# A change to a kernel

A Trainium2 kernel in raw Bass. Each change is traced through the code before it is run; then its result is given, and at the end why.

## The inputs

From the reference program:

~~~python
kernel_name = 'mk_lm_tower_d1_tok_ids1024_r4_4e2a29'
~~~

The reference program's inputs, by name, type and shape:

~~~text
x: int32 [4, 512]
L0_tok_weight: float32 [256, 50257]
L0_tok_bias: float32 [256]
L0_attn_x_r: float32 [1, 1, 256]
L0_attn_x_w: float32 [1, 1, 256]
L0_attn_x_k: float32 [1, 1, 256]
L0_attn_x_v: float32 [1, 1, 256]
L0_attn_x_a: float32 [1, 1, 256]
L0_attn_x_g: float32 [1, 1, 256]
L0_attn_w0: float32 [1, 1, 256]
L0_attn_w1: float32 [256, 64]
L0_attn_w2: float32 [64, 256]
L0_attn_a0: float32 [1, 1, 256]
L0_attn_a1: float32 [256, 64]
L0_attn_a2: float32 [64, 256]
L0_attn_v0: float32 [1, 1, 256]
L0_attn_v1: float32 [256, 32]
L0_attn_v2: float32 [32, 256]
L0_attn_g1: float32 [256, 128]
L0_attn_g2: float32 [128, 256]
L0_attn_k_k: float32 [1, 1, 256]
L0_attn_k_a: float32 [1, 1, 256]
L0_attn_r_k: float32 [4, 64]
L0_attn_Wr: float32 [256, 256]
L0_attn_Wk: float32 [256, 256]
L0_attn_Wv: float32 [256, 256]
L0_attn_Wo: float32 [256, 256]
L0_attn_ln_w: float32 [256]
L0_attn_ln_b: float32 [256]
L0_ffn_w_red: float32 [256, 16]
L0_ffn_wg: float32 [8, 16]
L0_ffn_W1: float32 [8, 256, 512]
L0_ffn_b1: float32 [8, 512]
L0_ffn_W2: float32 [8, 512, 256]
L0_ffn_b2: float32 [8, 256]
~~~

## The kernel

This version passes the check below. Parts that the changes do not touch are left out, as marked.

~~~python
import functools
from contextlib import ExitStack
import concourse.bass as bass
from concourse import mybir
F32 = mybir.dt.float32
U32 = mybir.dt.uint32
ALU = mybir.AluOpType
ACT = mybir.ActivationFunctionType
AX = mybir.AxisListType
B, T, C = 4, 512, 256
H, HS = 4, 64
L = 32
TILES = T // L
CH = 2
SLABS = TILES // CH
BLK = CH * B
NT = BLK * L
UN = CH * H
GR = 2 * H
SL = CH * L
E, HID, G = 8, 512, 16
# ... lines 22 to 24 left out
WB, XB = 4, 8
ROUTE = """scan_t more start tiles end base passed start2 place place2 place3 place_int slot_int slot base_no of_tile owner owner2 esum score spare""".split()
SORTED = TILES + E - 1
# ... lines 28 to 38 stand in the diff
          ("before", 128), ("tile_rows", TILES), ("tile_no", SORTED), ("slots", 128), ("row_no", TILES), ("spare_no", SORTED), ("mixes", 2 * len(MIXES)), ("headed", 2 * len(HEADED)), ("r_k_of", H),
          ("ln_rows", 2 * C)]
def routed(step):
    return ROUTE.index(step) + 1
# ... lines 43 to 52 stand in the diff
        def sem(name):
            return ctx.enter_context(nc.semaphore(name))
        at = [0]
        WORDS = 52000
        arena = ctx.enter_context(nc.sbuf_tensor("arena", [128, WORDS], F32))
        def carve(*dims):
            n = 1
            for d in dims:
                n *= d
            flat = arena[:, at[0]:at[0] + n]
            at[0] += n
            assert at[0] <= WORDS, at[0]
            if len(dims) == 1:
                return flat
            names = "abcdef"[:len(dims)]
            return flat.rearrange(f"p ({' '.join(names)}) -> p {' '.join(names)}",
                                  **{k: d for k, d in zip(names[:-1], dims[:-1])})
        res = xn2 = carve(TILES, C)
        cst = {}
# ... lines 72 to 79 left out
        stats = carve(CH, 6)
        stats2 = carve(TILES, 6)
        moments, moments2 = carve(CH, 2), carve(TILES, 2)
        stdev, rstd = carve(CH), carve(CH)
        stdev2, rstd2, less_mean2 = carve(TILES), carve(TILES), carve(TILES)
# ... lines 85 to 87 left out
        ident = cst["ident"]
        shared = at[0]
        bias_rows = carve(C)
        w_sb = {k: carve(2, C) for k in "rkvo"}
        w1_sb, a1_sb, v1_sb, g1_sb = carve(2, 64), carve(2, 64), carve(2, 32), carve(2, 128)
        w2_sb, a2_sb, v2_sb, g2_sb = carve(C), carve(C), carve(C), carve(C)
        xn = carve(CH, C)
        xT = carve(2, CH + 1, B * L)
        xx = carve(2, NT).rearrange("p a (b t) -> p a b t", b=BLK)
# ... lines 97 to 99 left out
        invp, kP, bP = (carve(GR * SL) for _ in range(3))
        prod = [carve(2, B, SL + 1) for _ in range(2)]
        ar = [carve(2, CH, B, 2 * L) for _ in range(2)]
        state = carve(B, 2, HS)
        v, v2nd, vgate, sig_w, gate, rtv = (carve(CH, C) for _ in range(6))
        vsum, rt = carve(UN), carve(UN)
        vc, gw, qg = ([carve(CH, C) for _ in range(2)] for _ in range(3))
        n_b, m_k = ([carve(UN, 2 * L) for _ in range(2)] for _ in range(2))
        k_tok, b_tok = ([carve(UN, HS) for _ in range(2)] for _ in range(2))
        tu = [carve(2, UN, L) for _ in range(2)]
        y_t = carve(UN, L)
        w_s, sa = carve(C), carve(C)
        ysq, yn, z = carve(CH, C), carve(CH, C), carve(CH, C)
# ... lines 113 to 119 stand in the diff
        wg_sb, wgn, wgsq, wgT, wgs = carve(G), carve(G), carve(G), carve(E), carve(3)
        logits, ex, onehot = carve(TILES, E), carve(TILES, E), carve(TILES, E)
        ones_sb, keep_e = carve(128), carve(E * TILES)
        top, topf = carve(TILES, E), carve(TILES)
# ... lines 124 to 140 left out
        o_b, o_s = ([carve(C) for _ in range(2)] for _ in range(2))
        ps = ctx.enter_context(nc.psum_tensor("ps", [128, 8, 512], F32))
        names = """wg_sum wg_inv fold_ps fold_ok route_ps top_ok route consts_in bias_in wk_in wr_in weights_in ids_in rows_in0 rows_in1 rows_in zeroed m_half w_half s_half biased res_ok stats1_ok
        mom1_ok sd1_ok rstd1_ok lessm_ok xn_ok xT_ps xT_carry xT_ok xx_ok mix_ok k_ps kk_ok sq_ok r_ps v_ps v_ok lv_ps lv_ok
        vd_ok lwa_ps la_ok vga_ps a_ok t1_ok vg_ok vs_ok v2_ok wup_ps sig_ok lg_ps g_ps g_ok cum_ps invp_ok nrm_ps nmax_ok
# ... lines 146 to 152 stand in the diff
        s = {n: sem(n) for n in names}
        block = ctx.enter_context(nc.Block())
        def after(engine, name, n, most=None):
            if n > 0:
                engine.wait_ge(s[name], n if most is None else min(n, most))
        def quarter(b):
            return slice(L * b, L * b + L)
        def half(e):
            return slice(HS * e, HS * e + HS)
# ... lines 162 to 167 left out
        def flat(x):
            return x.rearrange("p a b -> p (a b)")
        def per_unit(x):
            return x.rearrange("p c (h i) -> p (c h) i", h=H)
        @block.sync
# ... lines 173 to 178 stand in the diff
            for dst, src in ((v1_sb, v1), (w1_sb, w1), (a1_sb, a1), (g1_sb, g1)):
                sp.dma_start(dst, src[:, :, :]).then_inc(s["weights_in"], 16)
            for dst, src, rows in ((w2_sb, w2, 65), (a2_sb, a2, 128), (v2_sb, v2, 33), (g2_sb, g2, 128)):
                sp.dma_start(dst[0:rows, :], src[:, :]).then_inc(s["weights_in"], 16)
# ... lines 183 to 190 stand in the diff
                sp.dma_start(of[:, :, 1, :], res[:, i * CH:(i + 1) * CH, :]).then_inc(s["res_kept"], 16)
                sp.wait_ge(s["xn2_ok"], i + 1)
                sp.dma_start(of[:, :, 0, :], xn2[:, i * CH:(i + 1) * CH, :]).then_inc(s["xn2_kept"], 16)
            keep(0)
            for e in range(E):
                sp.dma_start(W2_sb[:, e * HC * C:(e + 1) * HC * C], W2[e]).then_inc(s["w2_in"], 16)
            sp.dma_start(b2_sb, b2[:, :]).then_inc(s["b2_in"], 16)
            for i in range(1, SLABS):
                keep(i)
            def load_w(q):
                if q >= WB:
                    sp.wait_ge(s["pre_ok"], q - WB + 1)
                e = sp.value_load(owner[0:1, q:q + 1], min_val=0, max_val=E - 1)
                sp.dma_start(W1_s[q % WB], W1[bass.ds(e, 1)].rearrange("e p x -> (e p) x")).then_inc(s[f"w1_in{q % WB}"], 16)
            sp.wait_ge(s["owner_u"], 1)
# ... lines 206 to 208 left out
        def _(pool):
# ... lines 210 to 218 left out
            def emit(step, i):
                n, par = i + 1, i % 2
                if step == "F.stats":
                    pool.wait_ge(s["biased"], n)
                    rows = res[:, i * CH:(i + 1) * CH, :]
                    P.tensor_tensor(rows, rows, bias_rows.unsqueeze(1).broadcast_to([128, CH, C]), ALU.add).then_inc(s["res_ok"], 1)
# ... lines 225 to 227 left out
                elif step == "P.vga":
                    pool.wait_ge(s["vg_ok"], n)
                    pool.wait_ge(s["vd_ok"], n)
                    P.tensor_tensor(v2nd, v2nd, vgate, ALU.mult).then_inc(s["vs_ok"], 1)
                    pool.wait_ge(s["vs_ok"], n)
                    P.tensor_tensor(v2nd, v2nd, v, ALU.add).then_inc(s["v2_ok"], 1)
                elif step == "P.g":
                    P.tensor_tensor(gw[par], gate, ln_w.unsqueeze(1).broadcast_to([128, CH, C]), ALU.mult)
                elif step == "P.vc":
                    pool.wait_ge(s["vmean_ok"], n)
                    P.tensor_tensor(per_unit(vc[par]), per_unit(v2nd), vmean.unsqueeze(2).broadcast_to([128, UN, HS]), ALU.subtract).then_inc(s["vc_ok"], 1)
                elif step == "P.q":
                    pool.wait_ge(s["rt_ok"], n)
                    P.tensor_tensor(per_unit(rtv), per_unit(v2nd), rt.unsqueeze(2).broadcast_to([128, UN, HS]), ALU.mult).then_inc(s["rtv_ok"], 1)
                    pool.wait_ge(s["rtv_ok"], n)
# ... lines 243 to 250 stand in the diff
                    P.tensor_tensor(z, yn, qg[par], ALU.add).then_inc(s["z_ok"], 1)
            for step, i in turns():
                emit(step, i)
# ... lines 254 to 258 left out
            pool.wait_ge(s["xn2_kept"], 16 * SLABS)
# ... lines 260 to 272 left out
        def _(act):
# ... lines 274 to 277 left out
            def emit(step, i):
                n, par = i + 1, i % 2
                if step == "F.rstd":
# ... lines 281 to 286 stand in the diff
                    for c in range(CH):
                        last = A.activation(xn[:, c, :], xn[:, c, :], ACT.Identity, scale=rstd[:, c:c + 1], bias=less_mean[:, c:c + 1])
                    last.then_inc(s["xn_ok"], 1)
                elif step == "F.xT":
                    after(act, "mix_ok", 6 * i)
                    A.copy(xT[:, :, 0, :], xT[:, :, CH, :]).then_inc(s["xT_carry"], 1)
                    act.wait_ge(s["xT_carry"], n)
                    act.wait_ge(s["xT_ps"], n)
                    A.copy(xT[:, :, 1:CH + 1, :], ps[:, 0, :].rearrange("p (a c t) -> p a c t", a=2, c=CH)).then_inc(s["xT_ok"], 1)
# ... lines 296 to 304 left out
                elif step == "P.r":
                    act.wait_ge(s["r_ps"], n)
                    A.copy(r, ps[:, 2, :])
                elif step == "P.v":
                    A.preload_act_table_set("sigmoid_and_others")
                    act.wait_ge(s["v_ps"], n)
                    A.copy(flat(v), ps[:, 3, :]).then_inc(s["v_ok"], 1)
# ... lines 312 to 317 stand in the diff
                    A.copy(low_a[64:128, :], ps[64:128, 1, 0:NT]).then_inc(s["la_ok"], 1)
                elif step == "P.vga":
                    act.wait_ge(s["vga_ps"], n)
# ... lines 321 to 327 left out
                    A.activation(flat(vgate), ps[:, 2, :], ACT.Sigmoid).then_inc(s["vg_ok"], 1)
                elif step == "P.wup":
                    act.wait_ge(s["wup_ps"], n)
                    A.activation(flat(sig_w), ps[:, 3, :], ACT.Sigmoid).then_inc(s["sig_ok"], 1)
# ... lines 332 to 335 left out
                elif step == "P.g":
                    act.wait_ge(s["g_ps"], n)
                    A.copy(flat(gate), ps[:, 0, :]).then_inc(s["g_ok"], 1)
                elif step == "P.decay":
# ... lines 340 to 344 left out
                    A.activation(invp, ps[:, 2, :], ACT.Exp, scale=-DECAY).then_inc(s["invp_ok"], 1)
                elif step == "P.norm":
# ... lines 347 to 349 left out
                    A.activation(inv, inv, ACT.Ln, scale=float(2 ** LIFT), bias=lifted_least).then_inc(s["lnk_ok"], 1)
                    act.wait_ge(s["lnk_ok"], n)
                    A.activation(inv, inv, ACT.Exp, scale=-0.5, bias=lift)
                elif step == "P.rt":
                    act.wait_ge(s["rt_ps"], n)
                    after(act, "rtv_ok", i)
                    A.copy(rt, ps[:, 1, 0:UN]).then_inc(s["rt_ok"], 1)
                elif step == "P.tokk":
                    act.wait_ge(s["tokk_ps"], n)
                    A.copy(flat(k_tok[par]), ps[:, 0, :]).then_inc(s["tokk_ok"], 1)
                elif step == "P.tokb":
                    act.wait_ge(s["tokb_ps"], n)
                    A.copy(flat(b_tok[par]), ps[:, 1, :]).then_inc(s["tokb_ok"], 1)
                elif step == "Q.W0":
                    act.wait_ge(s["w_ps"], 2 * i + 1)
                    A.copy(w_s, ps[:, 4, 0:C]).then_inc(s["w_ok"], 1)
                elif step == "Q.A0":
                    act.wait_ge(s["sa_ps"], 2 * i + 1)
                    A.copy(sa, ps[:, 4, C:2 * C]).then_inc(s["sa_ok"], 1)
                elif step == "Q.W1":
                    act.wait_ge(s["w_ps"], 2 * i + 2)
                    A.copy(w_s, ps[:, 4, 0:C]).then_inc(s["w_ok"], 1)
                elif step == "Q.A1":
                    act.wait_ge(s["sa_ps"], 2 * i + 2)
                    A.copy(sa, ps[:, 4, C:2 * C]).then_inc(s["sa_ok"], 1)
                elif step == "O.sq":
                    act.wait_ge(s["y_ps"], 2 * i + 2)
                    A.activation(flat(ysq), ps[:, 5, :], ACT.Square).then_inc(s["ysq_ok"], 1)
                elif step == "O.red":
                    act.wait_ge(s["yvar_ok"], n)
                    A.activation(yrs, yvar, ACT.Ln, scale=1.0 / HS, bias=eps_gn).then_inc(s["lny_ok"], 1)
                    act.wait_ge(s["lny_ok"], n)
                    A.activation(yrs, yrs, ACT.Exp, scale=-0.5).then_inc(s["yrs_ok"], 1)
                elif step == "N.rs":
                    rows = slice(i * CH, (i + 1) * CH)
                    act.wait_ge(s["mom2_ok"], n)
                    A.activation(stdev2[:, rows], moments2[:, rows, 1], ACT.Ln, bias=eps_ln).then_inc(s["sd2_ok"], 1)
                    act.wait_ge(s["sd2_ok"], n)
                    A.activation(rstd2[:, rows], stdev2[:, rows], ACT.Exp, scale=-0.5).then_inc(s["rstd2_ok"], 1)
                elif step == "N.xn":
                    act.wait_ge(s["lessm2_ok"], n)
                    act.wait_ge(s["res_kept"], 16 * n)
# ... lines 392 to 419 stand in the diff
                b = q % 2
                act.wait_ge(s["xsT_ps"], q + 1)
                if q >= 2:
                    act.wait_ge(s["h_ps"], q - 1)
                nc.scalar.copy(x_sT[b], ps[:, b, 0:256].rearrange("p (a t) -> p a t", a=2)).then_inc(s["xsT_ok"], 1)
# ... lines 425 to 436 left out
        def _(dve):
# ... lines 438 to 440 left out
            V.memset(keep_e, 1.0).then_inc(s["ffn_set"], 1)
            dve.wait_ge(s["ffn_set"], 1)
            V.memset(keep_e.rearrange("p (e t) -> p e t", t=TILES)[:, :, 0:1], 0.0).then_inc(s["ffn_set"], 1)
# ... lines 444 to 468 left out
            def emit(step, i):
# ... lines 470 to 529 left out
                elif step == "P.masks":
# ... lines 531 to 538 left out
                    V.tensor_tensor(t_0, t_0, cst["eye"].unsqueeze(1).broadcast_to([128, UN, L]), ALU.add).then_inc(s["t0_ok"], 1)
                    dve.wait_ge(s["t0_ok"], 2 * i + 2)
                    V.transpose(flat(u_0), flat(t_0)).then_inc(s["u_ok"], 1)
                elif step == "Q.X0":
                    dve.wait_ge(s["x_ps"], 4 * i + 1)
                    V.tensor_tensor(y_t, ps[:, 4, 0:UN * L].rearrange("p (u t) -> p u t", u=UN),
                                    cst["low"][:, 0 * L:1 * L].unsqueeze(1).broadcast_to([128, UN, L]), ALU.mult).then_inc(s["x_ok"], 1)
                elif step == "Q.T0":
                    dve.wait_ge(s["t_ps"], 4 * i + 1)
                    V.tensor_tensor(flat(t_m), ps[:, 6, 0:UN * L], flat(t_m), ALU.add).then_inc(s["t_ok"], 1)
                    dve.wait_ge(s["t_ok"], 4 * i + 1)
                    V.transpose(flat(u_m), flat(t_m)).then_inc(s["u_ok"], 1)
                elif step == "Q.X1":
                    dve.wait_ge(s["x_ps"], 4 * i + 2)
                    V.tensor_tensor(y_t, ps[:, 4, 0:UN * L].rearrange("p (u t) -> p u t", u=UN),
                                    cst["low"][:, 1 * L:2 * L].unsqueeze(1).broadcast_to([128, UN, L]), ALU.mult).then_inc(s["x_ok"], 1)
                elif step == "Q.T1":
                    dve.wait_ge(s["t_ps"], 4 * i + 2)
                    V.tensor_tensor(flat(t_m), ps[:, 6, 0:UN * L], flat(t_m), ALU.add).then_inc(s["t_ok"], 1)
                    dve.wait_ge(s["t_ok"], 4 * i + 2)
                    V.transpose(flat(u_m), flat(t_m)).then_inc(s["u_ok"], 1)
                elif step == "Q.X2":
                    dve.wait_ge(s["x_ps"], 4 * i + 3)
                    V.tensor_tensor(y_t, ps[:, 4, 0:UN * L].rearrange("p (u t) -> p u t", u=UN),
                                    cst["low"][:, 2 * L:3 * L].unsqueeze(1).broadcast_to([128, UN, L]), ALU.mult).then_inc(s["x_ok"], 1)
                elif step == "Q.T2":
                    dve.wait_ge(s["t_ps"], 4 * i + 3)
                    V.tensor_tensor(flat(t_m), ps[:, 6, 0:UN * L], flat(t_m), ALU.add).then_inc(s["t_ok"], 1)
                    dve.wait_ge(s["t_ok"], 4 * i + 3)
                    V.transpose(flat(u_m), flat(t_m)).then_inc(s["u_ok"], 1)
                elif step == "Q.X3":
                    dve.wait_ge(s["x_ps"], 4 * i + 4)
                    V.tensor_tensor(y_t, ps[:, 4, 0:UN * L].rearrange("p (u t) -> p u t", u=UN),
                                    cst["low"][:, 3 * L:4 * L].unsqueeze(1).broadcast_to([128, UN, L]), ALU.mult).then_inc(s["x_ok"], 1)
                elif step == "Q.T3":
                    dve.wait_ge(s["t_ps"], 4 * i + 4)
                    V.tensor_tensor(flat(t_m), ps[:, 6, 0:UN * L], flat(t_m), ALU.add).then_inc(s["t_ok"], 1)
# ... lines 576 to 582 stand in the diff
                    whole = prod[par][:, :, :, SL:SL + 1].rearrange("p h b x -> p b h x").broadcast_to([128, B, 2, HS])
                    V.tensor_tensor(state, state, whole, ALU.mult).then_inc(s["s_ok1"], 1)
                elif step == "O.red":
                    dve.wait_ge(s["ysq_ok"], n)
                    V.reduce_sum(yvar, per_unit(ysq), axis=AX.X).then_inc(s["yvar_ok"], 1)
                elif step == "O.yn":
# ... lines 589 to 599 stand in the diff
                        last = V.bn_stats(stats2[:, t, :], res[:, t, :])
                    last.then_inc(s["stats2_ok"], 1)
                    dve.wait_ge(s["stats2_ok"], n)
                    for t in range(i * CH, (i + 1) * CH):
                        last = V.bn_aggr(moments2[:, t, :], stats2[:, t, :])
                    last.then_inc(s["mom2_ok"], 1)
                elif step == "N.lm":
                    rows = slice(i * CH, (i + 1) * CH)
# ... lines 608 to 645 stand in the diff
            dve.wait_ge(s["route"], routed("scan_t"))
            V.tensor_tensor(more, cst["tile_rows"].unsqueeze(1).broadcast_to([128, E, TILES]),
                            upto_t[:, :, TILES - 1:TILES].broadcast_to([128, E, TILES]), ALU.is_lt).then_inc(s["route"], 1)
            V.tensor_tensor(start_t, upto_t, ps[:, 4, 128:256].rearrange("p (e t) -> p e t", e=E), ALU.subtract).then_inc(s["route"], 1)
            dve.wait_ge(s["route"], routed("more"))
            V.reduce_sum(tiles_e, more, axis=AX.X).then_inc(s["route"], 1)
            dve.wait_ge(s["route"], routed("tiles"))
            V.tensor_tensor_scan(end_e, ones_sb[:, 0:E], tiles_e, 0.0, ALU.mult, ALU.add).then_inc(s["route"], 1)
            dve.wait_ge(s["route"], routed("end"))
            V.tensor_tensor(base_e, end_e, tiles_e, ALU.subtract).then_inc(s["route"], 1)
            V.tensor_tensor(passed, end_e.unsqueeze(1).broadcast_to([128, SORTED, E]),
                            cst["tile_no"].unsqueeze(2).broadcast_to([128, SORTED, E]), ALU.is_le).then_inc(s["route"], 1)
            dve.wait_ge(s["route"], routed("base"))
            V.scalar_tensor_tensor(out=start_t, in0=base_e.unsqueeze(2).broadcast_to([128, E, TILES]), scalar=128.0, in1=start_t,
                                   op0=ALU.mult, op1=ALU.add).then_inc(s["route"], 1)
            dve.wait_ge(s["route"], routed("start2"))
            V.tensor_tensor(place_e, ps[:, 4, 0:128].rearrange("p (t e) -> p t e", e=E), start_t.rearrange("p e t -> p t e"),
                            ALU.add).then_inc(s["route"], 1)
            dve.wait_ge(s["route"], routed("place"))
            V.tensor_tensor(place_e, place_e, onehot, ALU.mult).then_inc(s["route"], 1)
            dve.wait_ge(s["route"], routed("place2"))
            V.reduce_sum(place_f, place_e, axis=AX.X).then_inc(s["route"], 1)
# ... lines 668 to 676 left out
            V.scalar_tensor_tensor(out=of_tile, in0=cst["tile_no"].unsqueeze(1).broadcast_to([128, TILES, SORTED]), scalar=128.0,
                                   in1=first_f.unsqueeze(2).broadcast_to([128, TILES, SORTED]), op0=ALU.mult, op1=ALU.is_equal).then_inc(s["route"], 1)
            V.reduce_sum(owner_f, passed, axis=AX.X).then_inc(s["route"], 1)
# ... lines 680 to 704 left out
            def result(q):
# ... lines 706 to 712 left out
                V.scalar_tensor_tensor(out=o_s[b], in0=o_b[b], scalar=row_score[:, q:q + 1], in1=x_s[q % XB][:, 1, :], op0=ALU.mult,
                                       op1=ALU.add).then_inc(s["o2_ok"], 1)
# ... lines 715 to 722 left out
        def _(pe):
# ... lines 724 to 733 left out
            def by_token(w, src, bank):
                for c in range(CH):
                    for kt in range(2):
                        last = mul(ps[:, bank, c * C:(c + 1) * C], src[:, kt, c * 128:(c + 1) * 128], w[:, kt, :], start=kt == 0, stop=kt == 1)
                return last
# ... lines 739 to 742 left out
            def to_tokens(src, bank):
                for c in range(CH):
                    for h2 in range(2):
                        last = nc.tensor.transpose(ps[:, bank, c * C + h2 * 128:c * C + (h2 + 1) * 128], chunk(src, h2, c), ident)
                return last
            def emit(step, i):
                n, par = i + 1, i % 2
# ... lines 750 to 756 stand in the diff
                    last.then_inc(s["xT_ps"], 1)
                elif step == "P.k":
                    if i == 0:
# ... lines 760 to 762 left out
                    headed(w_sb["k"], mix[0], 1).then_inc(s["k_ps"], 1)
                elif step == "P.r":
# ... lines 765 to 767 left out
                    after(pe, "nb_ok", i)
                    headed(w_sb["r"], mix[1], 2).then_inc(s["r_ps"], 1)
                elif step == "P.v":
                    if i == 0:
# ... lines 772 to 780 stand in the diff
                elif step == "P.lwa":
                    pe.wait_ge(s["mix_ok"], 6 * i + 5)
                    pe.wait_ge(s["nmax_ok"], n)
                    for kt in range(2):
                        mul(ps[0:64, 1, 0:NT], w1_sb[:, kt, :], mix[0][:, kt, :], start=kt == 0, stop=kt == 1)
# ... lines 786 to 809 left out
                elif step == "P.norm":
                    pe.wait_ge(s["sq_ok"], n)
                    after(pe, "tokb_ok", i)
                    mul(ps[:, 1, :], cst["ones_bd"], ksq, start=True, stop=True).then_inc(s["nrm_ps"], 1)
                elif step == "P.rt":
                    pe.wait_ge(s["rk_ok"], n)
                    for c in range(CH):
                        for h2 in range(2):
                            last = mul(ps[:, 1, c * H + 2 * h2:c * H + 2 * h2 + 2], chunk(rk, h2, c), r_k_of[:, 2 * h2:2 * h2 + 2], start=True, stop=True)
# ... lines 819 to 824 stand in the diff
                    to_tokens(bP, 1).then_inc(s["tokb_ps"], 1)
                elif step == "P.M":
                    pe.wait_ge(s["bP_ok"], n)
                    for hp in range(2):
                        for part, (src, bank) in enumerate(((bP, 2), (kP, 3))):
                            if hp:
                                pe.wait_ge(s["m_half"], 2 * i + part + 1)
                            for c in range(CH):
                                for h in (hp, hp + 2):
                                    for b in range(B):
                                        u = c * H + h
                                        last = mul(ps[quarter(b), bank, u * 2 * L:(u + 1) * 2 * L], chunk(src, h // 2, c)[half(hp), quarter(b)],
                                                   ar[par][half(hp), h // 2, c, b, :], start=True, stop=True)
                            if not hp:
                                last.then_inc(s["m_half"], 1)
# ... lines 840 to 845 stand in the diff
                            last = mul(ps[q, 4, u * L:(u + 1) * L], n_b[par][q, u, 0:L], u_m[q, u, :], start=True, stop=True)
                    last.then_inc(s["x_ps"], 1)
                elif step == "Q.T0":
# ... lines 849 to 967 left out
                elif step == "Q.W1":
# ... lines 969 to 974 left out
                    pe.wait_ge(s["s_ok0"], n)
# ... lines 976 to 993 left out
                elif step == "Q.A1":
                    pe.wait_ge(s["w_ok"], 2 * i + 2)
                    for h in range(H):
                        for b in range(B):
# ... lines 998 to 1034 stand in the diff
                            last = mul(ps[q, 5, 1 * C + h * HS:1 * C + (h + 1) * HS], n_b[par][q, 1 * H + h, L:2 * L], sa[q, half(h)],
                                       start=False, stop=True)
                    last.then_inc(s["y_ps"], 1)
                elif step == "O.zT":
# ... lines 1039 to 1082 stand in the diff
            for t in range(TILES):
                if t % FT == 0:
                    pe.wait_ge(s["slot_ok"], t // FT + 1)
                last = mm(ps[:, 5, 0:2 * SORTED], at_slot[:, t, :], flat(wanted[:, t]), start=t == 0, stop=t == TILES - 1)
# ... lines 1087 to 1131 left out
    P = "L0_attn_"
# ... lines 1133 to 1187 left out
~~~

## The check

Each version is built for the chip and then run in the instruction-level simulator with its race detector on. The run must end, and the outputs must be finite and agree with the reference within bounds. A version can fail by a data race, a semaphore race, a deadlock, NaN or inf, wrong values, a read of memory that it has not written, or a refusal by the build. The simulator fills memory that was never written with NaN and refuses most reads of bytes that still belong to an earlier tile.

## Change 1, to the kernel above

~~~diff
--- before.py
+++ after.py
@@ -28,11 +28,14 @@
 DECAY = -0.6065306597126334
 LIFT, LN2 = 20, 0.6931471805599453
 LN_EPS, GN_EPS, KEY_LEAST = 1e-5, 0.00064, 1e-24
-ORDER = """Q.X0:0 F.xn:2 P.norm:1 O.red:-1 R.T0:0 Q.T0:0 P.v:1 R.L0:0 Q.X1:0 P.lv:1 R.T1:0 Q.T1:0 P.lwa:1 R.L1:0 F.xT:2 O.yn:-1 N.st:-2
-Q.X2:0 P.vga:1 R.T2:0 F.xx:2 Q.T2:0 R.L2:0 P.key:1 P.wup:1 Q.W0:0 O.zT:-1 P.lg:1 N.rs:-2 Q.X3:0 R.T3:0 P.cum:1 P.vc:1 N.lm:-2 P.decay:1 N.xn:-2
-R.T6:-1 Q.T3:0 P.rt:1 R.L3:0 Q.A0:0 P.kP:1 P.ar:1 P.tokk:1 P.bP:1 Q.S0:0 R.T4:0 P.k:2 P.M:1 F.stats:3 F.rstd:3 P.q:1 O.out:-1 R.L6:-1 R.L4:0
-Q.W1:0 P.g:1 O.add:-1 R.T5:0 Q.A1:0 P.tokb:1 P.masks:1 Q.S1:0 R.L5:0 O.sq:0 P.r:2 R.T7:-2 R.L7:-2 E.norm:0 E.turn:0 E.fold:0""".split()
-EARLY = 2
+ORDER = """E.norm:3 E.turn:3 E.fold:3 E.mean:3
+Q.X0:0 F.xn:2 P.norm:1 O.red:-1 Q.T0:0 P.v:1 R.X:1 Q.X1:0 P.lv:1 Q.T1:0 P.lwa:1 F.xT:2 O.yn:-1 N.st:-2
+Q.X2:0 P.vga:1 F.xx:2 Q.T2:0 P.key:1 P.wup:1 Q.W0:0 O.zT:-1 P.lg:1 E.out:1 N.rs:-2 Q.X3:0 P.cum:1 P.vc:1 N.lm:-2 P.decay:1 N.xn:-2
+Q.T3:0 P.rt:1 Q.A0:0 P.kP:1 P.ar:1 P.tokk:1 P.bP:1 Q.S0:0 P.k:2 P.M:1 F.stats:3 F.rstd:3 P.q:1 O.out:-1
+Q.W1:0 P.g:1 O.add:-1 Q.A1:0 P.tokb:1 P.masks:1 Q.S1:0 O.sq:0 P.r:2 """.split()
+LAST = """Q.X0:7 O.red:6 O.yn:6 Q.T0:7 N.st:5 Q.X1:7 N.rs:5 N.lm:5 Q.T1:7 O.zT:6 N.xn:5 Q.X2:7 Q.T2:7 Q.W0:7 O.out:6 O.add:6 Q.X3:7 N.st:6 Q.T3:7 N.rs:6 N.lm:6
+N.xn:6 Q.A0:7 R.M:5 Q.S0:7 Q.W1:7 R.M:6 Q.A1:7 Q.S1:7 O.sq:7 O.red:7 O.yn:7 O.zT:7 O.out:7 R.M:7 O.add:7 N.st:7 N.rs:7 N.lm:7 N.xn:7""".split()
+CHOICES = {5: (0, 1, 12), 6: (1, 12, 14), 7: (2, 14, 16)}
 MIXES = ["x_k", "x_r", "x_v", "x_w", "x_a", "x_g"]
 HEADED = ["k_k", "k_a", "a0"]
 CONSTS = [("ident", 128), ("ones_bd", 128), ("tri", B * SL), ("within", 2 * L), ("pairs", L), ("eye", L), ("low", 4 * L), ("iota", E),
@@ -43,10 +46,12 @@
 def turns():
     steps = [(step[:step.index(":")], int(step[step.index(":") + 1:])) for step in ORDER]
     least, most = min(ahead for _, ahead in steps), max(ahead for _, ahead in steps)
-    for turn in range(-most, SLABS - least):
+    for turn in range(-most, SLABS - 1):
         for step, ahead in steps:
             if 0 <= turn + ahead < SLABS:
                 yield step, turn + ahead
+    for step in LAST:
+        yield step[:step.index(":")], int(step[step.index(":") + 1:])
 def build(nc, table, tokens, tok_bias, consts, W, w1, w2, a1, a2, v1, v2, g1, g2, w_red, wg, W1, W2, b2, kept, out):
     ctx = ExitStack()
     with ctx:
@@ -113,7 +118,8 @@
         yvar, yrs = carve(UN), carve(UN)
         zT = carve(2, NT)
         attn_end = at[0]
-        xT2 = [carve(2, CH * 128) for _ in range(2)]
+        woT, wz = carve(2, 2, 128), carve(2, E)
+        from_x, std1 = carve(TILES, E), carve(TILES)
         W2_sb = carve(E * HC * C)
         b2_sb = carve(E * C)
         wred_sb, wl = carve(2 * 128), carve(2, E)
@@ -146,7 +152,7 @@
         lnk_ok key_ok rk_ok ar_ok rt_ps rt_ok kP_ok bP_ok tokk_ps tokk_ok tokb_ps tokb_ok vsum_ok vmean_ok vc_ok rtv_ok
         rtvb_ok m_ps nb_ok t0_ok u_ok x_ps x_ok t_ps t_ok w_ps w_ok sa_ps sa_ok s_ps y_ps s_ok0 s_sum s_ok1 ysq_ok yvar_ok
         lny_ok yrs_ok yn_ok yg_ok z_ok zT_ps zT_ok o_ps slab_ok zero_ok ffn_in b2_in w2_in stats2_ok mom2_ok sd2_ok rstd2_ok
-        lessm2_ok xn2_ok wgn_ok xT2_ps xT2_ok lg2_ps
+        lessm2_ok xn2_ok wgn_ok lx_ok lz_ps qg_ok
         logits_ok onehot_ok dif_ok exp_ok ffn_set trash_in res_kept xn2_kept wanted_ok slot_ok
         lists_ok owner_u w1_in0 w1_in1 w1_in2 w1_in3 xs_in0 xs_in1 xs_in2 xs_in3 xs_in4 xs_in5 xs_in6 xs_in7 xsT_ps xsT_ok h_ps pre_ok act_ok o2_ps ob_ok o2_ok
         o_out0 o_out1""".split()
@@ -173,6 +179,8 @@
         def _(sp):
             sp.dma_start(bias_rows, tok_bias[:, :]).then_inc(s["bias_in"], 16)
             sp.dma_start(all_consts, consts[:, :]).then_inc(s["consts_in"], 16)
+            sp.dma_start(wred_sb[0:G, :], w_red[:, :]).then_inc(s["ffn_in"], 16)
+            sp.dma_start(wg_sb[0:E, :], wg[:, :]).then_inc(s["ffn_in"], 16)
             sp.dma_start(w_sb["k"], W[1]).then_inc(s["wk_in"], 16)
             sp.dma_start(w_sb["r"], W[0]).then_inc(s["wr_in"], 16)
             sp.dma_start(w_sb["v"], W[2]).then_inc(s["weights_in"], 16)
@@ -183,8 +191,6 @@
             sp.dma_start(w_sb["o"], W[3]).then_inc(s["weights_in"], 16)
             sp.wait_ge(s["zero_ok"], 1)
             sp.dma_start(kept[0:1, :].rearrange("r (w x) -> r w x", w=2), zero_row[0:1, :].unsqueeze(1).broadcast_to([1, 2, C])).then_inc(s["trash_in"], 16)
-            sp.dma_start(wred_sb[0:G, :], w_red[:, :]).then_inc(s["ffn_in"], 16)
-            sp.dma_start(wg_sb[0:E, :], wg[:, :]).then_inc(s["ffn_in"], 16)
             def keep(i):
                 of = kept[1 + i * CH * 128:1 + (i + 1) * CH * 128, :].rearrange("(c p) (w x) -> p c w x", p=128, w=2)
                 sp.wait_ge(s["slab_ok"], i + 1)
@@ -243,8 +249,10 @@
                     P.tensor_tensor(rtv, rtv, ln_b.unsqueeze(1).broadcast_to([128, CH, C]), ALU.add).then_inc(s["rtvb_ok"], 1)
                     pool.wait_ge(s["rtvb_ok"], n)
                     pool.wait_ge(s["g_ok"], n)
-                    P.tensor_tensor(qg[par], rtv, gate, ALU.mult)
-                elif step == "O.yn":
+                    last = P.tensor_tensor(qg[par], rtv, gate, ALU.mult)
+                    if i == SLABS - 1:
+                        last.then_inc(s["qg_ok"], 1)
+                elif step == "O.yn" and i < SLABS - 1:
                     pool.wait_ge(s["yn_ok"], n)
                     P.tensor_tensor(yn, yn, gw[par], ALU.mult).then_inc(s["yg_ok"], 1)
                     pool.wait_ge(s["yg_ok"], n)
@@ -281,6 +289,7 @@
                     act.wait_ge(s["mom1_ok"], n)
                     A.activation(stdev[:, 0:CH], moments[:, 0:CH, 1], ACT.Ln, bias=eps_ln).then_inc(s["sd1_ok"], 1)
                     act.wait_ge(s["sd1_ok"], n)
+                    A.activation(std1[:, i * CH:(i + 1) * CH], stdev[:, 0:CH], ACT.Exp, scale=0.5)
                     A.activation(rstd[:, 0:CH], stdev[:, 0:CH], ACT.Exp, scale=-0.5).then_inc(s["rstd1_ok"], 1)
                 elif step == "F.xn":
                     act.wait_ge(s["lessm_ok"], n)
@@ -312,6 +321,9 @@
                 elif step == "P.lv":
                     act.wait_ge(s["lv_ps"], n)
                     A.copy(low_v[0:32, :], ps[0:32, 0, 0:NT]).then_inc(s["lv_ok"], 1)
+                    for c in range(CH):
+                        last = A.activation(from_x[:, i * CH + c, :], ps[:, 0, C + c * E:C + (c + 1) * E], ACT.Identity, scale=std1[:, i * CH + c:i * CH + c + 1])
+                    last.then_inc(s["lx_ok"], 1)
                 elif step == "P.lwa":
                     act.wait_ge(s["lwa_ps"], n)
                     A.activation(low_w[0:64, :], ps[0:64, 1, 0:NT], ACT.Tanh)
@@ -392,28 +404,28 @@
                     for t in range(i * CH, (i + 1) * CH):
                         last = A.activation(xn2[:, t, :], res[:, t, :], ACT.Identity, scale=rstd2[:, t:t + 1], bias=less_mean2[:, t:t + 1])
                     last.then_inc(s["xn2_ok"], 1)
-                elif step[:3] == "R.T" and i == SLABS - 1:
-                    j = int(step[3:])
-                    act.wait_ge(s["xT2_ps"], j + 1)
-                    after(act, "lg2_ps", j - 1)
-                    A.copy(flat(xT2[j % 2]), ps[:, j % 2, :]).then_inc(s["xT2_ok"], 1)
-                elif step == "E.norm" and i == EARLY:
+                elif step == "E.norm" and i == 0:
                     act.wait_ge(s["wg_sum"], 3)
                     A.activation(wgs[0:E, 1:2], wgs[0:E, 1:2], ACT.Ln).then_inc(s["wg_inv"], 1)
                     act.wait_ge(s["wg_inv"], 1)
                     A.activation(wgs[0:E, 2:3], wgs[0:E, 1:2], ACT.Exp, scale=-0.5).then_inc(s["wg_inv"], 1)
-                elif step == "E.turn" and i == EARLY:
+                elif step == "E.turn" and i == 0:
                     act.wait_ge(s["fold_ps"], 1)
-                    A.copy(wgT[0:G, :], ps[0:G, 0, 0:E]).then_inc(s["fold_ok"], 1)
-                elif step == "E.fold" and i == EARLY:
+                    A.copy(wgT[0:G, :], ps[0:G, 4, 0:E]).then_inc(s["fold_ok"], 1)
+                elif step == "E.fold" and i == 0:
                     act.wait_ge(s["fold_ps"], 2)
-                    A.copy(flat(wl), ps[:, 0, 0:2 * E]).then_inc(s["fold_ok"], 1)
+                    A.copy(flat(wl), ps[:, 4, 2 * E:4 * E]).then_inc(s["fold_ok"], 1)
+                elif step == "E.out" and i == 0:
+                    act.wait_ge(s["fold_ps"], 4)
+                    A.copy(woT.rearrange("p a b x -> p (a b x)"), ps[:, 4, :]).then_inc(s["fold_ok"], 1)
+                    act.wait_ge(s["fold_ps"], 5)
+                    A.copy(flat(wz), ps[:, 6, 0:2 * E]).then_inc(s["fold_ok"], 1)
                 elif step == "O.zT":
                     act.wait_ge(s["zT_ps"], n)
-                    A.copy(flat(zT), ps[:, 7, :]).then_inc(s["zT_ok"], 1)
+                    A.copy(flat(zT), ps[:, 3 if i == SLABS - 2 else 7, :]).then_inc(s["zT_ok"], 1)
             for step, i in turns():
                 emit(step, i)
-            act.wait_ge(s["dif_ok"], 1)
+            act.wait_ge(s["dif_ok"], 2)
             A.activation(ex, ex, ACT.Exp).then_inc(s["exp_ok"], 1)
             A.preload_act_table_set("gelu_and_others")
             def copy_x(q):
@@ -576,7 +588,7 @@
                 elif step == "Q.S0":
                     dve.wait_ge(s["s_ps"], 2 * i + 1)
                     V.tensor_tensor(state_by, ps_state, state_by, ALU.add).then_inc(s["s_ok0"], 1)
-                elif step == "Q.S1":
+                elif step == "Q.S1" and i < SLABS - 1:
                     dve.wait_ge(s["s_ps"], 2 * i + 2)
                     V.tensor_tensor(state_by, ps_state, state_by, ALU.add).then_inc(s["s_sum"], 1)
                     dve.wait_ge(s["s_sum"], n)
@@ -589,11 +601,22 @@
                     dve.wait_ge(s["yrs_ok"], n)
                     V.scalar_tensor_tensor(out=per_unit(yn), in0=ps[:, 5, :].rearrange("p (u x) -> p u x", u=UN), scalar=1.0,
                                            in1=yrs.unsqueeze(2).broadcast_to([128, UN, HS]), op0=ALU.mult, op1=ALU.mult).then_inc(s["yn_ok"], 1)
+                    if i == SLABS - 1:
+                        dve.wait_ge(s["yn_ok"], n)
+                        dve.wait_ge(s["qg_ok"], 1)
+                        V.tensor_tensor(yn, yn, gw[par], ALU.mult).then_inc(s["yg_ok"], 1)
+                        dve.wait_ge(s["yg_ok"], n)
+                        V.tensor_tensor(z, yn, qg[par], ALU.add).then_inc(s["z_ok"], 1)
+                elif step == "O.out":
+                    rows = slice(i * CH, (i + 1) * CH)
+                    dve.wait_ge(s["lx_ok"], n)
+                    dve.wait_ge(s["lz_ps"], n)
+                    V.tensor_tensor(logits[:, rows, :], ps[:, 6, C:C + CH * E].rearrange("p (t e) -> p t e", e=E), from_x[:, rows, :], ALU.add).then_inc(s["logits_ok"], 1)
                 elif step == "O.add":
                     dve.wait_ge(s["res_ok"], n)
                     dve.wait_ge(s["o_ps"], n)
                     rows = res[:, i * CH:(i + 1) * CH, :].rearrange("p t c -> p (t c)")
-                    V.tensor_tensor(rows, ps[:, 7, :], rows, ALU.add).then_inc(s["slab_ok"], 1)
+                    V.tensor_tensor(rows, ps[:, 3 if i == SLABS - 2 else 7, :], rows, ALU.add).then_inc(s["slab_ok"], 1)
                 elif step == "N.st":
                     dve.wait_ge(s["slab_ok"], n)
                     for t in range(i * CH, (i + 1) * CH):
@@ -608,38 +631,41 @@
                     dve.wait_ge(s["rstd2_ok"], n)
                     V.scalar_tensor_tensor(out=less_mean2[:, rows], in0=moments2[:, rows, 0], scalar=-1.0, in1=rstd2[:, rows], op0=ALU.mult,
                                            op1=ALU.mult).then_inc(s["lessm2_ok"], 1)
-                elif step[:3] == "R.L" and i == SLABS - 1:
-                    j = int(step[3:])
-                    ours = range(j * CH, (j + 1) * CH)
-                    rows = slice(j * CH, (j + 1) * CH)
-                    dve.wait_ge(s["lg2_ps"], j + 1)
-                    V.tensor_copy(logits[:, rows, :], ps[:, 2 + j % 2, 0:CH * E].rearrange("p (t e) -> p t e", e=E)).then_inc(s["logits_ok"], 1)
-                    dve.wait_ge(s["logits_ok"], j + 1)
-                    for t in ours:
+                elif step == "R.M":
+                    j, first, past = CHOICES[i]
+                    rows = slice(first, past)
+                    dve.wait_ge(s["logits_ok"], n)
+                    for t in range(first, past):
                         last = V.max(top[:, t, :], logits[:, t, :])
                     last.then_inc(s["top_ok"], 1)
                     dve.wait_ge(s["top_ok"], 3 * j + 1)
-                    for t in ours:
+                    for t in range(first, past):
                         last = V.max_index(topi[:, t, :], top[:, t, :], logits[:, t, :])
                     last.then_inc(s["top_ok"], 1)
                     dve.wait_ge(s["top_ok"], 3 * j + 2)
                     V.tensor_copy(topf[:, rows], topi[:, rows, 0]).then_inc(s["top_ok"], 1)
                     dve.wait_ge(s["top_ok"], 3 * j + 3)
-                    V.tensor_tensor(onehot[:, rows, :], cst["iota"].unsqueeze(1).broadcast_to([128, CH, E]),
-                                    topf[:, rows].unsqueeze(2).broadcast_to([128, CH, E]), ALU.is_equal).then_inc(s["onehot_ok"], 1)
-                elif step == "E.norm" and i == EARLY:
+                    V.tensor_tensor(onehot[:, rows, :], cst["iota"].unsqueeze(1).broadcast_to([128, past - first, E]),
+                                    topf[:, rows].unsqueeze(2).broadcast_to([128, past - first, E]), ALU.is_equal).then_inc(s["onehot_ok"], 1)
+                elif step == "E.norm" and i == 0:
                     dve.wait_ge(s["ffn_in"], 32)
                     V.tensor_tensor(wgsq[0:E, :], wg_sb[0:E, :], wg_sb[0:E, :], ALU.mult).then_inc(s["wg_sum"], 1)
                     dve.wait_ge(s["wg_sum"], 1)
                     V.reduce_sum(wgs[0:E, 0:1], wgsq[0:E, :], axis=AX.X).then_inc(s["wg_sum"], 1)
                     dve.wait_ge(s["wg_sum"], 2)
                     V.tensor_scalar(wgs[0:E, 1:2], wgs[0:E, 0:1], 1e-8, None, ALU.max).then_inc(s["wg_sum"], 1)
-                elif step == "E.turn" and i == EARLY:
+                elif step == "E.turn" and i == 0:
                     dve.wait_ge(s["wg_inv"], 2)
                     V.tensor_scalar(wgn[0:E, :], wg_sb[0:E, :], wgs[0:E, 2:3], None, ALU.mult).then_inc(s["wgn_ok"], 1)
+                elif step == "E.mean" and i == 0:
+                    dve.wait_ge(s["fold_ps"], 3)
+                    V.scalar_tensor_tensor(out=wl, in0=ps[:, 5, 0:E].unsqueeze(1).broadcast_to([128, 2, E]), scalar=-1.0 / C, in1=wl,
+                                           op0=ALU.mult, op1=ALU.add).then_inc(s["fold_ok"], 1)
             for step, i in turns():
                 emit(step, i)
             V.tensor_tensor(ex, logits, top[:, :, 0:1].broadcast_to([128, TILES, E]), ALU.subtract).then_inc(s["dif_ok"], 1)
+            dve.wait_ge(s["dif_ok"], 1)
+            V.tensor_tensor(ex, ex, rstd2.unsqueeze(2).broadcast_to([128, TILES, E]), ALU.mult).then_inc(s["dif_ok"], 1)
             dve.wait_ge(s["ffn_set"], 2)
             dve.wait_ge(s["route_ps"], 1)
             V.tensor_tensor_scan(upto_t.rearrange("p e t -> p (e t)"), keep_e, ps[:, 4, 128:256], 0.0, ALU.mult, ALU.add).then_inc(s["route"], 1)
@@ -750,7 +776,7 @@
                 t_m, u_m = tu[par][:, 0], tu[par][:, 1]
                 if step == "F.xT":
                     pe.wait_ge(s["xn_ok"], n)
-                    after(pe, "lv_ok", i)
+                    after(pe, "lx_ok", i)
                     for p in range(2):
                         for c in range(CH):
                             last = nc.tensor.transpose(ps[:, 0, p * NT + c * 128:p * NT + (c + 1) * 128], xn[:, c, p * 128:(p + 1) * 128], ident)
@@ -772,9 +798,15 @@
                         pe.wait_ge(s["weights_in"], 16 * 10)
                     pe.wait_ge(s["mix_ok"], 6 * i + 3)
                     by_token(w_sb["v"], mix[2], 3).then_inc(s["v_ps"], 1)
+                elif step == "R.X":
+                    if i == 0:
+                        pe.wait_ge(s["fold_ok"], 3)
+                    after(pe, "g_ok", i)
+                    after(pe, "lx_ok", i)
+                    for c in range(CH):
+                        for p in range(2):
+                            mul(ps[:, 0, C + c * E:C + (c + 1) * E], xT[:, p, c + 1, :], wl[:, p, :], start=p == 0, stop=p == 1)
                 elif step == "P.lv":
-                    if i == EARLY + 2:
-                        pe.wait_ge(s["fold_ok"], 2)
                     for kt in range(2):
                         last = mul(ps[0:32, 0, 0:NT], v1_sb[:, kt, :], mix[2][:, kt, :], start=kt == 0, stop=kt == 1)
                     last.then_inc(s["lv_ps"], 1)
@@ -819,6 +851,7 @@
                     last.then_inc(s["rt_ps"], 1)
                 elif step == "P.tokk":
                     pe.wait_ge(s["kP_ok"], n)
+                    pe.wait_ge(s["lx_ok"], n)
                     to_tokens(kP, 0).then_inc(s["tokk_ps"], 1)
                 elif step == "P.tokb":
                     after(pe, "kk_ok", i + 2, 1 * SLABS)
@@ -840,6 +873,8 @@
                     last.then_inc(s["m_ps"], 1)
                 elif step == "Q.X0":
                     pe.wait_ge(s["u_ok"], 4 * i + 1)
+                    if i == 0:
+                        pe.wait_ge(s["fold_ok"], 5)
                     for u in range(UN):
                         for b in range(B):
                             q = quarter(b)
@@ -998,37 +1033,40 @@
                             q = quarter(b)
                             last = mul(ps[q, 4, C + h * HS:C + (h + 1) * HS], t_m[q, 1 * H + h, :], w_s[q, half(h)], start=True, stop=True)
                     last.then_inc(s["sa_ps"], 1)
-                    after(pe, "slab_ok", i)
-                    for h in range(H):
-                        for b in (0, 1):
-                            q = quarter(b)
-                            last = mul(ps[half(h % 2), 6 + b % 2, b // 2 * 128 + h // 2 * HS:b // 2 * 128 + (h // 2 + 1) * HS], k_tok[par][q, 1 * H + h, :],
-                                       vc[par][q, 1, half(h)], start=h < 2, stop=False)
+                    if i < SLABS - 1:
+                        after(pe, "slab_ok", i)
+                        for h in range(H):
+                            for b in (0, 1):
+                                q = quarter(b)
+                                last = mul(ps[half(h % 2), 6 + b % 2, b // 2 * 128 + h // 2 * HS:b // 2 * 128 + (h // 2 + 1) * HS], k_tok[par][q, 1 * H + h, :],
+                                           vc[par][q, 1, half(h)], start=h < 2, stop=False)
                 elif step == "Q.S1":
                     pe.wait_ge(s["sa_ok"], 2 * i + 2)
-                    for h in range(H):
-                        for b in (0, 1):
-                            q = quarter(b)
-                            last = mul(ps[half(h % 2), 6 + b % 2, b // 2 * 128 + h // 2 * HS:b // 2 * 128 + (h // 2 + 1) * HS], b_tok[par][q, 1 * H + h, :],
-                                       sa[q, half(h)], start=False, stop=True)
-                    last.then_inc(s["s_half"], 1)
+                    if i < SLABS - 1:
+                        for h in range(H):
+                            for b in (0, 1):
+                                q = quarter(b)
+                                last = mul(ps[half(h % 2), 6 + b % 2, b // 2 * 128 + h // 2 * HS:b // 2 * 128 + (h // 2 + 1) * HS], b_tok[par][q, 1 * H + h, :],
+                                           sa[q, half(h)], start=False, stop=True)
+                        last.then_inc(s["s_half"], 1)
                     for h in range(H // 2):
                         for b in range(B):
                             q = quarter(b)
                             last = mul(ps[q, 5, 1 * C + h * HS:1 * C + (h + 1) * HS], n_b[par][q, 1 * H + h, L:2 * L], sa[q, half(h)],
                                        start=False, stop=True)
-                    pe.wait_ge(s["s_half"], 2 * i + 2)
-                    for h in range(H):
-                        for b in (2, 3):
-                            q = quarter(b)
-                            last = mul(ps[half(h % 2), 6 + b % 2, b // 2 * 128 + h // 2 * HS:b // 2 * 128 + (h // 2 + 1) * HS], k_tok[par][q, 1 * H + h, :],
-                                       vc[par][q, 1, half(h)], start=False, stop=False)
-                    for h in range(H):
-                        for b in (2, 3):
-                            q = quarter(b)
-                            last = mul(ps[half(h % 2), 6 + b % 2, b // 2 * 128 + h // 2 * HS:b // 2 * 128 + (h // 2 + 1) * HS], b_tok[par][q, 1 * H + h, :],
-                                       sa[q, half(h)], start=False, stop=True)
-                    last.then_inc(s["s_ps"], 1)
+                    if i < SLABS - 1:
+                        pe.wait_ge(s["s_half"], 2 * i + 2)
+                        for h in range(H):
+                            for b in (2, 3):
+                                q = quarter(b)
+                                last = mul(ps[half(h % 2), 6 + b % 2, b // 2 * 128 + h // 2 * HS:b // 2 * 128 + (h // 2 + 1) * HS], k_tok[par][q, 1 * H + h, :],
+                                           vc[par][q, 1, half(h)], start=False, stop=False)
+                        for h in range(H):
+                            for b in (2, 3):
+                                q = quarter(b)
+                                last = mul(ps[half(h % 2), 6 + b % 2, b // 2 * 128 + h // 2 * HS:b // 2 * 128 + (h // 2 + 1) * HS], b_tok[par][q, 1 * H + h, :],
+                                           sa[q, half(h)], start=False, stop=True)
+                        last.then_inc(s["s_ps"], 1)
                     for h in range(H // 2, H):
                         for b in range(B):
                             q = quarter(b)
@@ -1039,44 +1077,50 @@
                     pe.wait_ge(s["z_ok"], n)
                     for p in range(2):
                         for c in range(CH):
-                            last = nc.tensor.transpose(ps[:, 7, p * NT + c * 128:p * NT + (c + 1) * 128], z[:, c, p * 128:(p + 1) * 128], ident)
+                            last = nc.tensor.transpose(ps[:, 3 if i == SLABS - 2 else 7, p * NT + c * 128:p * NT + (c + 1) * 128], z[:, c, p * 128:(p + 1) * 128], ident)
                     last.then_inc(s["zT_ps"], 1)
-                elif step[:3] == "R.T" and i == SLABS - 1:
-                    j = int(step[3:])
-                    pe.wait_ge(s["xn2_ok"], j + 1)
-                    if j < 2:
-                        pe.wait_ge(s["g_ok" if j == 0 else "tokb_ok"], SLABS)
+                elif step == "E.turn" and i == 0:
+                    pe.wait_ge(s["wgn_ok"], 1)
+                    nc.tensor.transpose(ps[0:G, 4, 0:E], wgn[0:E, :], ident[0:E, 0:E]).then_inc(s["fold_ps"], 1)
+                elif step == "E.fold" and i == 0:
+                    pe.wait_ge(s["fold_ok"], 1)
+                    for p in range(2):
+                        last = mul(ps[:, 4, (2 + p) * E:(3 + p) * E], wred_sb[0:G, p * 128:(p + 1) * 128], wgT[0:G, :], start=True, stop=True)
+                    last.then_inc(s["fold_ps"], 1)
+                elif step == "E.mean" and i == 0:
+                    pe.wait_ge(s["fold_ok"], 2)
+                    pe.wait_ge(s["ffn_set"], 1)
+                    for p in range(2):
+                        last = mul(ps[:, 5, 0:E], ones_sb, wl[:, p, :], start=p == 0, stop=p == 1)
+                    last.then_inc(s["fold_ps"], 1)
+                elif step == "E.out" and i == 0:
+                    pe.wait_ge(s["fold_ok"], 3)
+                    pe.wait_ge(s["weights_in"], 16 * 10)
+                    for p in range(2):
+                        for kt in range(2):
+                            last = nc.tensor.transpose(ps[:, 4, (p * 2 + kt) * 128:(p * 2 + kt + 1) * 128], w_sb["o"][:, kt, p * 128:(p + 1) * 128], ident)
+                    last.then_inc(s["fold_ps"], 1)
+                    pe.wait_ge(s["fold_ok"], 4)
+                    for kt in range(2):
+                        for p in range(2):
+                            last = mul(ps[:, 6, kt * E:(kt + 1) * E], woT[:, p, kt, :], wl[:, p, :], start=p == 0, stop=p == 1)
+                    last.then_inc(s["fold_ps"], 1)
+                elif step == "O.out":
+                    if i == SLABS - 2:
+                        pe.wait_ge(s["t_ok"], 4 * SLABS - 1)
                     else:
-                        pe.wait_ge(s["xT2_ok"], j - 1)
-                    for p in range(2):
-                        for c in range(CH):
-                            last = nc.tensor.transpose(ps[:, j % 2, p * NT + c * 128:p * NT + (c + 1) * 128], xn2[:, j * CH + c, p * 128:(p + 1) * 128], ident)
-                    last.then_inc(s["xT2_ps"], 1)
-                elif step[:3] == "R.L" and i == SLABS - 1:
-                    j = int(step[3:])
-                    pe.wait_ge(s["xT2_ok"], j + 1)
-                    after(pe, "logits_ok", j - 1)
+                        after(pe, "s_ok0", i + 2, 1 * SLABS)
+                    pe.wait_ge(s["zT_ok"], n)
+                    after(pe, "logits_ok", i)
                     for c in range(CH):
                         for p in range(2):
-                            last = mul(ps[:, 2 + j % 2, c * E:(c + 1) * E], xT2[j % 2][:, p, c * 128:(c + 1) * 128], wl[:, p, :], start=p == 0, stop=p == 1)
-                    last.then_inc(s["lg2_ps"], 1)
-                elif step == "E.turn" and i == EARLY:
-                    pe.wait_ge(s["wgn_ok"], 1)
-                    pe.wait_ge(s["g_ok"], i + 2)
-                    nc.tensor.transpose(ps[0:G, 0, 0:E], wgn[0:E, :], ident[0:E, 0:E]).then_inc(s["fold_ps"], 1)
-                elif step == "E.fold" and i == EARLY:
-                    pe.wait_ge(s["fold_ok"], 1)
-                    for p in range(2):
-                        last = mul(ps[:, 0, p * E:(p + 1) * E], wred_sb[0:G, p * 128:(p + 1) * 128], wgT[0:G, :], start=True, stop=True)
-                    last.then_inc(s["fold_ps"], 1)
-                elif step == "O.out":
-                    after(pe, "s_ok0", i + 2, 1 * SLABS)
-                    pe.wait_ge(s["zT_ok"], n)
-                    by_token(w_sb["o"], zT, 7).then_inc(s["o_ps"], 1)
+                            last = mul(ps[:, 6, C + c * E:C + (c + 1) * E], zT[:, p, c * 128:(c + 1) * 128], wz[:, p, :], start=p == 0, stop=p == 1)
+                    last.then_inc(s["lz_ps"], 1)
+                    by_token(w_sb["o"], zT, 3 if i == SLABS - 2 else 7).then_inc(s["o_ps"], 1)
             for step, i in turns():
                 emit(step, i)
             mm = nc.tensor.matmul
-            pe.wait_ge(s["onehot_ok"], SLABS)
+            pe.wait_ge(s["onehot_ok"], 3)
             mm(ps[:, 4, 0:128], cst["before"], onehot.rearrange("p t e -> p (t e)"), start=True, stop=True)
             mm(ps[:, 4, 128:256], ones_sb, onehot.rearrange("p t e -> p e t"), start=True, stop=True).then_inc(s["route_ps"], 1)
             pe.wait_ge(s["wanted_ok"], 1)
~~~

### Trace

1. The diff in order.
 - `ORDER`/`LAST`/`CHOICES`: the R.T/R.L steps go; E.norm, E.turn and E.fold move to the start, E.mean, E.out, R.X and R.M are new, the tail gets its own order.
 - `turns()`: turns end at 6, then `LAST`.
 - carve: `xT2` out; `woT`, `wz`, `from_x`, `std1` in.
 - semaphores: `lx_ok`, `lz_ps`, `qg_ok` replace three.
 - sync queue: `w_red` and `wg` load earlier.
 - Pool: `qg_ok` on slab 7; no `O.yn` for slab 7.
 - ACT: `std1`, `from_x`, folds in banks 4 and 6, `zT` from bank 3 for slab 6.
 - DVE: no Q.S1 for slab 7, tail `yn`/`z`, logits in O.out, R.M, E.mean, scaling by `rstd2`.
 - PE: R.X in bank 0, folds, state products skipped for slab 7, lz in bank 6, output in bank 3 for slab 6.

2. Does the schedule cover every step? The most ahead is 3, so turns run -3 to 6. Turn 6 gives Q on 6, P on 7, O on 5 (`O.sq:0` on 6), N on 4. `LAST` then holds every Q step for 7, O for 6 and 7, N for 5, 6 and 7, and R.M for 5, 6, 7. Each slab is covered once.

3. Fold chain. `fold_ps` gets 1 (E.turn), 2 (E.fold), 3 (E.mean), 4 and 5 (E.out). `fold_ok` gets ACT 1, ACT 2, DVE 3, ACT 4, ACT 5; each increment waits on a `fold_ps` that PE raised after the previous `fold_ok`. Bank 4 is rewritten by E.out after `fold_ok` 3, so ACT's reads are over. First Q.X0 waits `fold_ok` 5, so banks 4 and 6 are free. `weights_in` 160 is ten loads: four first-layer, four second-layer, v and o. `wz` is woT's transpose times `wl`, giving Wo·wl with the right axes. Whether PE has `consts_in` ordered before `ident` at turn -3, and where `ones_sb` is set, lie in lines left out.

4. Arithmetic. `wl` has its column mean removed, so x·wl equals std1·(xn·wl). Adding z·wz gives the logits without `rstd2`; the factor is positive, so the argmax stands, and `ex` is multiplied by `rstd2` before the exponential. `std1` is written before the `rstd1_ok` increment on ACT and ACT waits `lessm_ok` later, so its reads are ordered.

5. R.X in bank 0, columns 256 to 271. Does P.lv's `start` damage it? It clears bits, not data, as the Trainium skill's PSUM page states, and both R.X groups are already finished. Overwrite: `F.xT` waits `lx_ok` i, and `P.tokk` waits `lx_ok` n, which covers slab 7 where no F.xT follows. `xT` slots 1 and 2 are rewritten by ACT only after `xT_ps`, and those transposes follow R.X in PE order, where matmuls complete in program order by the TensorE page. For these writes it is closed on the printed lines.

6. lz in bank 6, columns 256 to 271, with `start=True`. Could it clear an open state group? Slab t-1's O.out waits `s_ok0` t+1, so S0 of slab t is evacuated; Q.A1 opens the next group after `slab_ok`, which DVE raises after its lz read. For slab 6 the wait is `t_ok` 31, which is T2 of slab 7 (4·7+3). T3 then writes bank 6 only with `y_t` of X3, and DVE does X3 after `O.out:6`. For slab 7, `s_ok0` 8 and `logits_ok` 7 close it.

7. Tail `yn` for slab 7 on DVE reads `gw[1]`. Does `qg_ok` cover it? P.q stands before P.g in `ORDER`, so `qg_ok` does not. However, Pool issues `O.yn:6` after P.g of slab 7; its `z_ok` 7 leads to `zT_ps`, `zT_ok`, `o_ps` 7, and DVE's `O.add:6` waits that before `O.yn:7`. Each Q7 core does its share of one instruction before the next, so completion of the later one covers `gw`. The same chain orders `yg_ok`'s eighth increment after Pool's seven, and the rewrite of `z`.

8. Skipped state work for slab 7: `s_half` 16 and `s_ps` 16 are not raised, and the waits on them are skipped too. `y_ps` is still raised inside Q.S1, so O.sq proceeds. The removed `slab_ok` wait guarded bank 7 against the output of slab 6, which now sits in bank 3. Bank 3's P.M data of slab 7 were consumed before `u_ok` 29, which Q.X0 waits.

9. R.M by hand, with `j, first, past = CHOICES[i]`.
 - i=5: (0, 1, 12), waits `logits_ok` 6, tiles 1 to 11.
 - i=6: (1, 12, 14), waits 7, tiles 12 and 13.
 - i=7: (2, 14, 16), waits 8, tiles 14 and 15.
 `top_ok` reaches 3, 6, 9 and matches `3 * j + 1..3`; `onehot_ok` reaches 3, which PE awaits. The counts agree, but the ranges total 11+2+2 = 15 tiles of `TILES` = 16.

10. Is tile 0 handled elsewhere? `logits[:, 0, :]` is written by `O.out` of slab 0. The only printed writers of `top`, `topi`, `topf` and `onehot` loop over `range(first, past)` or slice `rows`; the removed R.L had begun at `j * CH` = 0. So `top[:, 0, :]`, `topf[:, 0]` and `onehot[:, 0, :]` have no printed writer.

11. First readers: `V.tensor_tensor(ex, logits, top[:, :, 0:1].broadcast_to(...), ALU.subtract)` covers all 16 tiles and so reads `top[:, 0, 0]`. PE's `mm(ps[:, 4, 0:128], cst["before"], onehot...)` streams all 128 columns, tile 0 included, and `place_e * onehot` does so again. `top` is a carve of its own after `attn_end`, so the bytes there are the simulator's NaN fill. The read is certain on every schedule; no wait affects it.

12. Weighing. The semaphores, banks and algebra followed above hold; the doubtful unseen lines are PE's `consts_in` and the setting of `ones_sb`. The certain fault is the choice range beginning at tile 1, which leaves tile 0's maximum and one-hot unwritten while the routing reads them. The NaN that would follow is its consequence; the forecast is a read of memory never written.

Verdict before the run: it reads memory that it has not written, or goes out of bounds (chance of passing: 4 in 100).

### Result

The version read memory that it had not written, or went out of bounds.

~~~text
RuntimeError: Attempt to read data for sbuf tensor arena (id: 6) accessed memory that's partially uninitialized
~~~

## Trying a fix

Steps 9 to 11 found it: `5: (0, 1, 12)` leaves tile 0 of `top` and `onehot` unwritten, and the `ex` subtraction and routing read all 16 tiles. That fits the message's partially uninitialized `arena`. The range must start at 0.

~~~diff
--- before.py
+++ after.py
@@ -36,5 +36,5 @@
 LAST = """Q.X0:7 O.red:6 O.yn:6 Q.T0:7 N.st:5 Q.X1:7 N.rs:5 N.lm:5 Q.T1:7 O.zT:6 N.xn:5 Q.X2:7 Q.T2:7 Q.W0:7 O.out:6 O.add:6 Q.X3:7 N.st:6 Q.T3:7 N.rs:6 N.lm:6
 N.xn:6 Q.A0:7 R.M:5 Q.S0:7 Q.W1:7 R.M:6 Q.A1:7 Q.S1:7 O.sq:7 O.red:7 O.yn:7 O.zT:7 O.out:7 R.M:7 O.add:7 N.st:7 N.rs:7 N.lm:7 N.xn:7""".split()
-CHOICES = {5: (0, 1, 12), 6: (1, 12, 14), 7: (2, 14, 16)}
+CHOICES = {5: (0, 0, 12), 6: (1, 12, 14), 7: (2, 14, 16)}
 MIXES = ["x_k", "x_r", "x_v", "x_w", "x_a", "x_g"]
 HEADED = ["k_k", "k_a", "a0"]
~~~

The three ranges now hold 12, 2 and 2 tiles, 16 in all. The `logits_ok` wait of 6 already covers tile 0, and `top_ok` and `onehot_ok` count per choice, so they stay 9 and 3. No space is added. The remaining risk is a fault hidden by the early stop, in the routing or in the left-out lines that set `ones_sb` and order `consts_in`; the followed chains make it small. Chance of passing: 94 in 100.

The patched version passed the check.

The run confirms that starting the first range at tile 0 removes the refused read, and that no second fault stood behind it in the simulator; the patched version was not run on a chip. The patch cures the fault with one number, adds no wait and gives up nothing of the change. The pass does not show by itself which read the simulator refused first.

## Why change 1 failed

The deciding rule is the stated check: a version can fail by a read of memory that it has not written. Before the change the removed `R.L` steps protected these lines, since `j * CH` started at 0 and covered two tiles for each slab. On a chip (not run) tile 0's 128 tokens would be routed by leftover bytes, so by the code the results could not be relied on.

The trace in hindsight. The forecast before the first run was right. Steps 9 and 10 decided it, and step 11 found the readers. The recounts agree: `fold_ps` and `fold_ok` to 5, `t_ok` 31, `s_ok0` capped at 8, `u_ok` 29. Step 3 left PE's order after `consts_in` and the setting of `ones_sb` to omitted lines; the patched version differs only in the one tuple and passed, so that doubt closes for the simulator. The same pass supports the closures in steps 3 to 8 there.

To carry over. When a uniform per-slab loop is replaced by a table of hand-written ranges, add the ranges up against the full tile count that later reads span; semaphore counts per range can agree while a tile is missing.
